# A change to a kernel

A Trainium2 kernel in raw Bass. Each change is traced through the code before it is run; then its result is given, and at the end why.

## The inputs

From the reference program:

~~~python
kernel_name = 'mk_decoder_preln_d2_seqx_r4_52ee72'
~~~

The reference program's inputs, by name, type and shape:

~~~text
x: float32 [2, 512, 512]
ctx_2048: float32 [2, 1024, 512]
L0_attn_Wq: float32 [512, 512]
L0_attn_Wk: float32 [512, 512]
L0_attn_Wv: float32 [512, 512]
L0_attn_Wo: float32 [512, 512]
L0_xattn_wq: float32 [512, 512]
L0_xattn_bq: float32 [512]
L0_xattn_wkv: float32 [1024, 512]
L0_xattn_bkv: float32 [1024]
L0_xattn_wp: float32 [512, 512]
L0_xattn_bp: float32 [512]
L0_ffn_wg: float32 [8, 512]
L0_ffn_w1: float32 [8, 512, 704]
L0_ffn_w2: float32 [8, 352, 512]
L1_attn_w_project: float32 [1536, 512]
L1_attn_w_out: float32 [512, 512]
L1_xattn_q_w: float32 [512, 2048]
L1_xattn_q_b: float32 [2048]
L1_xattn_k_w: float32 [512, 2048]
L1_xattn_k_b: float32 [2048]
L1_xattn_v_w: float32 [512, 2048]
L1_xattn_v_b: float32 [2048]
L1_xattn_ki_w: float32 [512, 2048]
L1_xattn_ki_b: float32 [2048]
L1_xattn_vi_w: float32 [512, 2048]
L1_xattn_vi_b: float32 [2048]
L1_xattn_o_w: float32 [2048, 512]
L1_xattn_o_b: float32 [512]
L1_xattn_nq_s: float32 [2048]
L1_xattn_nkt_s: float32 [2048]
L1_xattn_nki_s: float32 [2048]
L1_ffn_sw1: float32 [2, 512, 352]
L1_ffn_sb1: float32 [2, 352]
L1_ffn_sw2: float32 [2, 352, 512]
L1_ffn_sb2: float32 [2, 512]
L1_ffn_rw1: float32 [32, 512, 352]
L1_ffn_rb1: float32 [32, 352]
L1_ffn_rw2: float32 [32, 352, 512]
L1_ffn_rb2: float32 [32, 512]
L1_ffn_router_w: float32 [512, 32]
L1_ffn_router_b: float32 [32]
~~~

## The kernel

This version passes the check below. Parts that the changes do not touch are left out, as marked.

~~~python
from contextlib import ExitStack
import numpy as np
import concourse.bass as bass
from concourse import mybir
P = 128
B, S, D = 2, 512, 512
T = B * S
NT = T // P
KC = D // P
H = 16
DH = D // H
HPC = P // DH
CTX = 1024
# ... lines 14 to 19 left out
NIMG = 257
# ... lines 21 to 31 left out
X_AXIS = mybir.AxisListType.X
# ... lines 33 to 35 left out
    def sbuf(self, name, shape, dt=F32):
        return self.stack.enter_context(self.nc.sbuf_tensor(f"{self.name}_{name}", shape, dt))
    def sem(self, name):
        s = self.nc.alloc_semaphore(f"{self.name}_{name}")
        self.sems.append(s)
        return s
# ... lines 42 to 56 left out
            def _(sp):
                sp.dma_start(g.x[:, :, :], x.rearrange("(t p) d -> p t d", p=P)).then_inc(loaded, 16)
                sp.dma_start(g.ident[:, :], ident).then_inc(loaded, 16)
                sp.dma_start(g.ones[:, :], ones).then_inc(loaded, 16)
            @block.vector
            def _(dve):
                dve.wait_ge(loaded, 48)
                nc.vector.tensor_copy(g.ident16[:, :], g.ident[:, :]).then_inc(cast, 1)
                nc.vector.memset(g.ln_eps[:, :], LN_EPS).then_inc(cast, 1)
                nc.vector.memset(g.rms_eps[:, :], RMS_EPS).then_inc(cast, 1)
                dve.wait_ge(cast, 3)
def layer_norm(nc, g, name, turn=True, rows_dram=None, prefetch=None):
    with Stage(nc, name) as st:
# ... lines 70 to 75 left out
        rstd_done, normed, turned, copied = st.sem("rstd_done"), st.sem("normed"), st.sem("turned"), st.sem("copied")
        rows_stored = st.sem("rows_stored")
        with nc.Block() as block:
            if prefetch is not None:
                @block.sync
                def _(sp):
                    prefetch(sp)
            if rows_dram is not None:
                @block.sync
                def _(sp):
                    for half in range(2):
                        a, b = half * NT // 2, (half + 1) * NT // 2
                        sp.wait_ge(normed, b)
                        sp.dma_start(rows_dram[a * P:b * P, :].rearrange("(t p) d -> p t d", p=P),
                                     xn[:, a:b, :]).then_inc(rows_stored, 16)
                    sp.wait_ge(rows_stored, 32)
            @block.vector
            def _(dve):
# ... lines 94 to 101 left out
                for t in range(NT):
                    nc.vector.tensor_scalar(xn[:, t, :], g.x[:, t, :], mv[:, t, 0:1], rstd[:, t:t + 1],
                                            ALU.subtract, ALU.mult).then_inc(normed, 1)
            @block.scalar
            def _(act):
                act.wait_ge(mean_done, NT)
                nc.scalar.activation(std[:, :], mv[:, :, 1], ACT.Sqrt, bias=g.ln_eps[:, 0:1]).then_inc(std_done, 1)
                for t in range(NT if turn else 0):
                    act.wait_ge(turned, t + 1)
                    nc.scalar.activation(g.xt[:, :, t * P:(t + 1) * P],
                                         g.ps[:, t % 4, :].rearrange("p (k c) -> p k c", k=KC),
                                         ACT.Copy).then_inc(copied, 1)
            @block.tensor
            def _(pe):
                for t in range(NT if turn else 0):
                    pe.wait_ge(normed, t + 1)
# ... lines 118 to 121 left out
                                                 g.ident[:, :])
                    mm.then_inc(turned, 1)
def self_attention(nc, g, name, wqkv, wo, rope, mask):
# ... lines 125 to 131 stand in the diff
        wo_loaded = st.sem("wo_loaded")
        w = st.sbuf("w", [P, KC, 3 * D])
        w_loaded = [st.sem(f"w_loaded{n}") for n in range(3)]
# ... lines 135 to 140 left out
        with Stage(nc, name + "_proj") as pr:
            project_self(nc, g, pr, w, w_loaded, rope, qt, kt, v, wos, wo, wo_loaded, masks, mask)
        with Stage(nc, name + "_core") as co:
            attention_core(nc, g, co, qt, kt, v, ot, S // P, masks)
        with Stage(nc, name + "_out") as ou:
            made, added = ou.sem("made"), ou.sem("added")
            with nc.Block() as block:
                @block.tensor
                def _(pe):
                    pe.wait_ge(wo_loaded, 16)
                    for t in range(NT):
                        b, s = divmod(t * P, S)
                        if t >= 4:
                            pe.wait_ge(added, t - 3)
                        for k in range(KC):
                            mm = nc.tensor.matmul(g.ps[:, t % 4, :], ot[:, b * KC + k, s:s + P], wos[:, k, :],
# ... lines 157 to 159 left out
                def _(dve):
                    for t in range(NT):
                        dve.wait_ge(made, t + 1)
                        nc.vector.tensor_tensor(g.x[:, t, :], g.x[:, t, :], g.ps[:, t % 4, :],
                                                ALU.add).then_inc(added, 1)
def project_self(nc, g, st, w, w_loaded, rope, qt, kt, v, wos, wo, wo_loaded, masks, mask):
    made, copied = st.sem("made"), st.sem("copied")
    v_made, v_copied = st.sem("v_made"), st.sem("v_copied")
    units = [(c, b, dst, part) for part, dst in enumerate((qt, kt)) for c in range(KC) for b in range(B)]
    RAW = 3
    if rope:
        cos, sin, swap = st.sbuf("cos", [P, S]), st.sbuf("sin", [P, S]), st.sbuf("swap", [P, P])
# ... lines 172 to 178 stand in the diff
            if rope:
                sp.dma_start(cos[:, :], rope[0]).then_inc(r_loaded, 16)
                sp.dma_start(sin[:, :], rope[1]).then_inc(r_loaded, 16)
                sp.dma_start(swap[:, :], rope[2]).then_inc(r_loaded, 16)
            sp.dma_start(wos[:, :, :], wo.rearrange("(k p) n -> p k n", p=P)).then_inc(wo_loaded, 16)
            sp.dma_start(masks[:, :], mask).then_inc(wo_loaded, 16)
            sp.wait_ge(wo_loaded, 32)
        @block.tensor
        def _(pe):
            def swap_pairs(j):
                pe.wait_ge(copied, j + 1)
                if j == 0:
                    pe.wait_ge(r_loaded, 48)
# ... lines 192 to 195 left out
            for j, (c, b, dst, part) in enumerate(units):
# ... lines 197 to 200 left out
                for k in range(KC):
                    mm = nc.tensor.matmul(g.ps[:, j % 4, :], w[:, k, part * D + c * P:part * D + (c + 1) * P],
                                          g.xt[:, k, b * S:(b + 1) * S], start=(k == 0), stop=(k == KC - 1))
                mm.then_inc(made, 1)
                if rope and j >= 1:
                    swap_pairs(j - 1)
            if rope:
                swap_pairs(len(units) - 1)
            pe.wait_ge(w_loaded[2], 16)
            for t in range(NT):
                if t >= 2:
                    pe.wait_ge(v_copied, t - 1)
# ... lines 213 to 217 left out
        def _(act):
            for j, (c, b, dst, part) in enumerate(units):
                act.wait_ge(made, j + 1)
                if rope and j >= RAW:
                    act.wait_ge(cos_done, j - RAW + 1)
                    act.wait_ge(swapped, j - RAW + 1)
                out = raw[:, j % RAW, :] if rope else dst[:, b * KC + c, :]
                nc.scalar.activation(out, g.ps[:, j % 4, :], ACT.Copy,
                                     scale=DH ** -0.5 if part == 0 else 1.0).then_inc(copied, 1)
# ... lines 227 to 239 stand in the diff
                    if j >= 2:
                        pool.wait_ge(rotated, j - 1)
                    nc.gpsimd.tensor_tensor(rc[:, j % 2, :], raw[:, j % RAW, :], cos[:, :],
                                            ALU.mult).then_inc(cos_done, 1)
        if rope:
            @block.vector
            def _(dve):
                dve.wait_ge(r_loaded, 48)
                for j, (c, b, dst, part) in enumerate(units):
# ... lines 249 to 251 left out
                    dve.wait_ge(sin_done, j + 1)
                    dve.wait_ge(cos_done, j + 1)
                    nc.vector.tensor_tensor(dst[:, b * KC + c, :], rc[:, j % 2, :], rs[:, j % 2, :],
# ... lines 255 to 278 stand in the diff
    mask_done = st.sem("mask_done")
    max_made, max_done = st.sem("max_made"), st.sem("max_done")
# ... lines 281 to 512 stand in the diff
    NKT = CTX // P
# ... lines 514 to 520 stand in the diff
            project_cross0(nc, g, pr, xn, ctxt, wq, bq_cols, wkvt, bk_cols, bkv, wp, qt, kt, v, wpt, wp_scale)
        ot = qt
        with Stage(nc, name + "_core") as co:
            attention_core(nc, g, co, qt, kt, v, ot, NKT)
        with Stage(nc, name + "_out") as ou:
            output_cross0(nc, g, ou, ot, wpt, wp_scale, bp)
def project_cross0(nc, g, st, xn, ctxt, wq, bq_cols, wkvt, bk_cols, bkv, wp, qt, kt, v, wpt, wp_scale):
    NKT = CTX // P
    NCH = B * CTX // 512
    RING = 2
    w_rows = [qt[:, 0:KC, :], qt[:, KC:2 * KC, :]]
# ... lines 532 to 536 left out
    ctx = st.sbuf("ctx", [P, RING, KC, 512])
# ... lines 538 to 540 left out
    top = st.sbuf("top", [P, NT + 2 * KC])
# ... lines 542 to 547 left out
    bv = st.sbuf("bv", [P, D])
# ... lines 549 to 551 left out
    ctx_loaded = [st.sem(f"ctx_loaded{n}") for n in range(RING)]
    tops, scaled, inverted, shifted, clipped = (st.sem("tops"), st.sem("scaled"), st.sem("inverted"),
                                                st.sem("shifted"), st.sem("clipped"))
    ints = st.sem("ints")
# ... lines 556 to 562 stand in the diff
    jobs += [(w_rows[1][:, c, :], w_int[1][:, c, :], KC + NT + c) for c in range(KC)]
    NJ = len(jobs)
    def load_chunk(sp, n):
        sp.dma_start(ctx[:, n % RING, :, :], ctxt[:, n * 512:(n + 1) * 512].rearrange("(k p) n -> p k n", p=P)
                     ).then_inc(ctx_loaded[n % RING], 16)
    def load_first(sp):
# ... lines 569 to 572 left out
        sp.dma_start(bv[:, :], bkv[D:2 * D].partition_broadcast(P)).then_inc(b_loaded, 16)
        sp.dma_start(wkv[:, :, D:2 * D], wkvt[:, D:2 * D].rearrange("(k p) n -> p k n", p=P)).then_inc(wkv_loaded, 16)
        for n, src in enumerate((wq, wp)):
            sp.dma_start(w_rows[n][:, :, :], src.rearrange("(c p) n -> p c n", p=P)).then_inc(w_loaded[n], 16)
# ... lines 577 to 585 stand in the diff
                sp.wait_ge(k_made, KC * (n - RING + 1))
                sp.wait_ge(v_made, 4 * (n - RING + 1))
                load_chunk(sp, n)
        @block.vector
        def _(dve):
            def round_rows(first, n, group):
                for j in range(first, first + n):
                    nc.vector.tensor_reduce(top[:, j:j + 1], jobs[j][0], X_AXIS, ALU.max,
                                            apply_absolute_value=True).then_inc(tops, 1)
                dve.wait_ge(tops, first + n)
                nc.vector.tensor_scalar(scale[:, first:first + n], top[:, first:first + n], 1.0 / 127.0, 1e-8,
# ... lines 597 to 600 left out
                for j in range(first, first + n):
                    if j >= 2:
                        dve.wait_ge(ints, j - 1)
                    nc.vector.tensor_scalar(rounded[:, j % 2, :], jobs[j][0], inv[:, j:j + 1], ROUND, ALU.mult,
                                            ALU.add).then_inc(shifted, 1)
# ... lines 606 to 608 left out
            def values(n):
                for t in range(4):
# ... lines 611 to 620 stand in the diff
            dve.wait_ge(w_loaded[0], 16)
            round_rows(0, KC, 0)
            values(1)
            round_rows(KC, NT, 1)
            values(2)
# ... lines 626 to 629 left out
            values(3)
# ... lines 631 to 637 left out
            for j in range(2 * KC):
                c, b = divmod(j, B)
# ... lines 640 to 642 left out
                nc.vector.scalar_tensor_tensor(qs[:, j % 2, :], g.ps[:, j % 4, :], wq_scale[:, c:c + 1],
                                               xs_row[:, b * S:(b + 1) * S], ALU.mult, ALU.mult).then_inc(q_scaled, 1)
        @block.scalar
        def _(act):
# ... lines 647 to 653 left out
            def whole(first, n):
                for j in range(first, first + n):
                    act.wait_ge(clipped, j + 1)
                    nc.scalar.activation(jobs[j][1], rounded[:, j % 2, :], ACT.Copy, bias=-ROUND).then_inc(ints, 1)
            def turn(n, dst):
                act.wait_ge(turned, n + 1)
                nc.scalar.activation(dst, g.ps[:, 6 + n % 2, 0:256].bitcast(BF16).rearrange("p (k c) -> p k c", k=KC),
                                     ACT.Copy).then_inc(turned_done, 1)
# ... lines 662 to 675 left out
            for n in range(2):
                act.wait_ge(row_made, 4 * (n + 1))
                nc.scalar.activation(xs_row[:, n * 512:(n + 1) * 512], g.ps[:, 4 + n, :], ACT.Copy).then_inc(row_done, 1)
# ... lines 679 to 729 left out
def output_cross0(nc, g, st, ot, wpt, wp_scale, bp):
# ... lines 731 to 733 left out
    top, scale, inv = st.sbuf("top", [P, NT]), st.sbuf("scale", [P, NT]), st.sbuf("inv", [P, NT])
# ... lines 735 to 738 left out
    rows, tops, scaled, inverted = st.sem("rows"), st.sem("tops"), st.sem("scaled"), st.sem("inverted")
# ... lines 740 to 745 left out
        def _(sp):
            sp.dma_start(bps[:, :], bp.partition_broadcast(P)).then_inc(b_loaded, 16)
        @block.gpsimd
        def _(pool):
            pool.wait_ge(b_loaded, 16)
            for t in range(NT):
                nc.gpsimd.tensor_tensor(g.x[:, t, :], g.x[:, t, :], bps[:, :], ALU.add).then_inc(biased, 1)
# ... lines 753 to 829 left out
def router(nc, g, st, wr, bias, experts, top_k, gates, iota_e, pick, best):
# ... lines 831 to 833 left out
    top = st.sbuf("top", [P, NT])
    total, inv = st.sbuf("total", [P, NT]), st.sbuf("inv", [P, NT])
    at, atf = st.sbuf("at", [P, NT, 8], U32), st.sbuf("atf", [P, NT, 8])
# ... lines 837 to 839 left out
    loaded, made, exped, step = st.sem("loaded"), st.sem("made"), st.sem("exped"), st.sem("step")
# ... lines 841 to 845 left out
        def _(sp):
            sp.dma_start(w[:, :, :], wr.rearrange("(k p) e -> p k e", p=P)).then_inc(loaded, 16)
            sp.dma_start(iota[:, :], iota_e[0:experts].partition_broadcast(P)).then_inc(loaded, 16)
            if bias is not None:
                sp.dma_start(bs[:, :], bias.partition_broadcast(P)).then_inc(loaded, 16)
        @block.tensor
        def _(pe):
            pe.wait_ge(loaded, 32 if bias is None else 48)
            for t in range(NT):
                for k in range(KC):
                    mm = nc.tensor.matmul(g.ps[:, 0, t * experts:(t + 1) * experts], g.xt[:, k, t * P:(t + 1) * P],
                                          w[:, k, :], start=(k == 0), stop=(k == KC - 1))
            mm.then_inc(made, 1)
        @block.scalar
        def _(act):
            act.wait_ge(step, 3)
            nc.scalar.activation(logit[:, :, :], logit[:, :, :], ACT.Exp).then_inc(exped, 1)
# ... lines 863 to 899 left out
def shared_expert(nc, g, st, a, e, share, pool_work=None, top_k=0, add_picks=None, out=None):
# ... lines 901 to 912 left out
    with nc.Block() as block:
# ... lines 914 to 928 left out
            def _(pool):
                pool_work(pool, picks_added)
# ... lines 931 to 954 left out
        def _(act):
            act.wait_ge(w1_loaded, 32)
            for u in range(HU):
                half, f = divmod(u, NF)
                f0, fn = FCH[f]
                act.wait_ge(h_made, u + 1)
                nc.scalar.activation(ht[0:fn, f, half * 512:(half + 1) * 512], g.ps[0:fn, u % 4, :], ACT.Relu,
                                     bias=b1[0:fn, f:f + 1]).then_inc(h_done, 1)
        @block.vector
        def _(dve):
            def add(t):
# ... lines 966 to 984 left out
def place_tokens(nc, g, st, a, experts, top_k, pick, places, block_row, blocks, zeros_stored, table):
# ... lines 986 to 995 left out
    spread = st.sbuf("spread", [P, top_k, NT * experts])
    place = st.sbuf("place", [P, top_k * NT])
    past = st.sbuf("past", [1, blocks, experts])
    row = st.sbuf("row", [1, blocks])
    zeros = st.sbuf("zeros", [P, blocks])
    loaded, step, ranked, zeroed = st.sem("loaded"), st.sem("step"), st.sem("ranked"), st.sem("zeroed")
    with nc.Block() as block:
        @block.sync
        def _(sp):
            sp.dma_start(earlier[:, :], a["earlier"]).then_inc(loaded, 16)
            sp.dma_start(iota[:, :], a["iota"].partition_broadcast(P)).then_inc(loaded, 16)
            sp.wait_ge(zeroed, 1)
            sp.dma_start(table.rearrange("(p n) o -> p (n o)", p=P), zeros[:, :]).then_inc(zeros_stored, 16)
        @block.gpsimd
        def _(pool):
            nc.gpsimd.memset(zeros[:, :], 0.0).then_inc(zeroed, 1)
# ... lines 1012 to 1069 left out
def place_tokens_back(nc, g, st, table, blocks, scattered, top_k, index):
    rows = st.sbuf("rows", [blocks, P])
# ... lines 1072 to 1074 left out
        def _(sp):
            sp.wait_ge(scattered, 16 * top_k * NT)
            sp.dma_start(rows[:, :], table.rearrange("(n p) o -> n (p o)", p=P)).then_inc(loaded, 16)
        @block.tensor
        def _(pe):
            pe.wait_ge(loaded, 16)
            nc.tensor.transpose(g.ps[:, 0, 0:blocks], rows[:, :], g.ident[0:blocks, 0:blocks]).then_inc(turned, 1)
        @block.vector
        def _(dve):
            dve.wait_ge(turned, 1)
            nc.vector.tensor_copy(index[:, :], g.ps[:, 0, 0:blocks]).then_inc(done, 1)
            dve.wait_ge(done, 1)
def experts_by_block(nc, g, st, w1, w2, b1_cols, gated, blocks, block_row, index, rows_dram, y_dram):
# ... lines 1088 to 1122 left out
    with nc.Block() as block:
        @block.sync
        def _(sp):
            def step(i, s, first=False, last=False):
# ... lines 1127 to 1137 left out
        def _(pool):
            def put(i, s):
                nc.gpsimd.tensor_copy(idx[:, s:s + 1], index[:, bass.ds(R * i + s, 1)]).then_inc(idx_put, 1)
            def step(i, s, first=False, last=False):
# ... lines 1142 to 1154 left out
        def _(pe):
            def turn(i, s, free):
# ... lines 1157 to 1172 left out
            def step(i, s, first=False, last=False):
# ... lines 1174 to 1198 left out
        def _(act):
            def rows(i, s, free):
# ... lines 1201 to 1210 left out
            def step(i, s, first=False, last=False):
# ... lines 1212 to 1244 left out
        def _(dve):
# ... lines 1246 to 1251 left out
            def step(i, s, first=False, last=False):
# ... lines 1253 to 1268 left out
def combine(nc, g, st, top_k, places, best, y_dram, last=None):
    RING = 8
    rows = st.sbuf("rows", [P, RING, D])
# ... lines 1272 to 1294 left out
        def _(pool):
            gather(pool, added)
        @block.vector
        def _(dve):
            for t in range(NT):
                add_picks(dve, t, added)
# ... lines 1301 to 1330 left out
                def _(sp):
                    sp.dma_start(ids[:, :], a["ids"]).then_inc(ids_loaded, 16)
                    sp.wait_ge(ids_loaded, 16)
                @block.vector
                def _(dve):
                    nc.vector.memset(share[:, :], 1.0 / NSH).then_inc(set_, 1)
                    dve.wait_ge(set_, 1)
        def scatter(pool, _=None):
# ... lines 1339 to 1347 left out
                def _(pool):
                    scatter(pool)
# ... lines 1350 to 1364 left out
        def _(sp):
            sp.dma_start(b2[:, :], b2_rows).then_inc(loaded, 16)
# ... lines 1367 to 1379 left out
        def _(act):
            act.wait_ge(turned, 1)
            nc.scalar.activation(gt[:, :], g.ps[0:experts, 0:2, :].rearrange("p a n -> p (a n)"),
                                 ACT.Copy).then_inc(done, 1)
        @block.vector
        def _(dve):
            for t in range(NT):
                dve.wait_ge(made, t + 1)
                nc.vector.tensor_tensor(g.x[:, t, :], g.x[:, t, :], g.ps[:, 4 + t % 4, :], ALU.add).then_inc(added, 1)
def cross_attention1(nc, g, name, a):
    NKT = CTX // P
# ... lines 1391 to 1393 left out
    with Stage(nc, name) as st:
# ... lines 1395 to 1404 left out
        ot = st.sbuf("ot", [P, B * H, S])
# ... lines 1406 to 1414 left out
                def _(pool):
                    pool.wait_ge(o_loaded, 32)
                    for t in range(NT):
                        nc.gpsimd.tensor_tensor(g.x[:, t, :], g.x[:, t, :], bo[:, :], ALU.add).then_inc(biased, 1)
# ... lines 1419 to 1430 left out
                def _(dve):
                    for t in range(NT):
                        dve.wait_ge(made, t + 1)
                        dve.wait_ge(biased, t + 1)
                        nc.vector.tensor_tensor(g.x[:, t, :], g.x[:, t, :], g.ps[:, t % 4, :],
                                                ALU.add).then_inc(added, 1)
# ... lines 1437 to 1440 left out
def project_kq1(nc, g, st, a, ctx_high, ctx_low, k_dram, q_dram, rk, rq, k_scale):
    UH = 6
    EVEN = NIMG // 2 * 2
# ... lines 1444 to 1468 left out
    total, rooted, inverted, scaled = st.sem("total"), st.sem("rooted"), st.sem("inverted"), st.sem("scaled")
# ... lines 1470 to 1481 left out
    with nc.Block() as block:
# ... lines 1483 to 1520 left out
        def _(pe):
            def head(i, slot, first=False):
                h = 2 * i + slot
                pe.wait_ge(w_lows, h + 1)
                for u in range(UH):
# ... lines 1526 to 1532 left out
                    if u >= 4:
                        parts = [(2, x_high, x_low, u, 0, (u - 4) * S, (u - 3) * S)]
                    elif u in (0, 2):
                        parts = [(0, ctx_high, ctx_low, 6 + u // 2, 0, u * 512, u * 512 + EVEN + 2),
# ... lines 1537 to 1661 left out
def project_v1(nc, g, st, a, ctx_high, ctx_low, v_dram):
    NKT = CTX // P
    HG = 512 // DX
    NG = H // HG
    EDGE, REST = divmod(NIMG, P)
    assert REST == 1
    RING = 4
# ... lines 1669 to 1671 left out
    rows = g.xt[:, 0:2, :].rearrange("p k (a n) -> p (k a) n", n=512)
# ... lines 1673 to 1731 left out
        def _(act):
            for n in range(NG):
                if n >= 2:
                    act.wait_ge(made, UT * (n - 1))
                for m in range(2):
                    act.wait_ge(loaded[m], 32 * (n + 1))
                    nc.scalar.activation(w_high[n % 2][:, m, :, :], w[:, m, :, :], ACT.Copy).then_inc(w_highs, 1)
# ... lines 1739 to 1743 left out
        def _(pool):
            pool.wait_ge(w_lows, 2)
            for n in range(1, NG):
                for m in range(2):
                    split_low(pool, nc.gpsimd, n, m)
# ... lines 1749 to 1774 left out
def attention_core1(nc, g, st, a, k_dram, q_dram, v_dram, rk, rq, k_scale, ot, wo, bo, o_loaded):
    NKT, QB = CTX // P, S // P
    HP, U = 2, 2 * QB
    NI = B * H // HP
    NB = NI // B
    SB, SKEW, PR = 2, 3, 4
# ... lines 1781 to 1787 left out
    nmax, rsum, rinv = st.sbuf("nmax", [P, PR, 2]), st.sbuf("rsum", [P, PR, 2]), st.sbuf("rinv", [P, PR, 2])
# ... lines 1789 to 1791 left out
    scores = st.sem("scores")
    max_done = st.sem("max_done")
    exp_done = st.sem("exp_done")
# ... lines 1795 to 1977 left out
            def _(sp):
                sp.dma_start(out.rearrange("(t p) d -> p t d", p=P), g.x[:, :, :]).then_inc(stored, 16)
                sp.wait_ge(stored, 16)
# ... lines 1981 to 1986 left out
        g.xt = sb("normed", [P, KC, T])
        g.ident, g.ident16, g.ones = sb("identity", [P, P]), sb("identity16", [P, P], BF16), sb("all_ones", [P, P])
        g.ln_eps, g.rms_eps = sb("ln_eps", [P, 1]), sb("rms_eps", [P, 1])
        g.ps = stack.enter_context(nc.psum_tensor("ps", [P, 8, 512], F32))
# ... lines 1991 to 2065 left out
~~~

## The check

Each version is built for the chip and then run in the instruction-level simulator with its race detector on. The run must end, and the outputs must be finite and agree with the reference within bounds. A version can fail by a data race, a semaphore race, a deadlock, NaN or inf, wrong values, a read of memory that it has not written, or a refusal by the build. The simulator fills memory that was never written with NaN and refuses most reads of bytes that still belong to an earlier tile. The race detector takes semaphore waits and drains, with what follows from them, as order. Queue order serves between TensorE's matmuls and transposes, except in the row-tile case below; on another engine it does not order a compute instruction's write after an earlier compute instruction's read, whatever the distance. It also counts as data races, when nothing orders them, two engines on one PSUM bank and 32-partition quadrant, reads included; two matmuls from different row tiles of one tiling mode into one bank and quadrant; and two Pool instructions in which different Q7 cores both read or both write the same 16 partitions, the cores being counted from each operand's start partition. A wait on an engine's compute instruction covers its earlier compute instructions. Most reads of SBUF or PSUM bytes last written under another tensor's name are refused, padding included.

## Change 1, to the kernel above

~~~diff
--- before.py
+++ after.py
@@ -125,7 +125,7 @@
     with Stage(nc, name) as st:
         qt = st.sbuf("qt", [P, B * KC, S])
         kt = st.sbuf("kt", [P, B * KC, S])
-        v = st.sbuf("v", [P, B, S // P, H // 2, 3, DH])
+        v = st.sbuf("v", [P, B, S // P, D])
         ot = qt
         wos = st.sbuf("wo", [P, KC, D])
         masks = st.sbuf("mask", [P, P])
@@ -172,7 +172,7 @@
         raw, rc, rs = st.sbuf("raw", [P, RAW, S]), st.sbuf("rc", [P, 2, S]), st.sbuf("rs", [P, 2, S])
         swapped, cos_done, sin_done, rotated = (st.sem("swapped"), st.sem("cos_done"), st.sem("sin_done"),
                                                 st.sem("rotated"))
-    r_loaded, ones_put = st.sem("r_loaded"), st.sem("ones_put")
+    r_loaded = st.sem("r_loaded")
     with nc.Block() as block:
         @block.sync
         def _(sp):
@@ -227,13 +227,10 @@
             for t in range(NT):
                 b, kb = divmod(t, S // P)
                 act.wait_ge(v_made, t + 1)
-                nc.scalar.activation(v[:, b, kb, :, 0:3:2, :],
-                                     g.ps[:, 6 + t % 2, :].rearrange("p (c h d) -> p c h d", h=2, d=DH),
-                                     ACT.Copy).then_inc(v_copied, 1)
-        @block.gpsimd
-        def _(pool):
-            nc.gpsimd.memset(v[:, :, :, :, 1, :], 1.0).then_inc(ones_put, 1)
-            if rope:
+                nc.scalar.activation(v[:, b, kb, :], g.ps[:, 6 + t % 2, :], ACT.Copy).then_inc(v_copied, 1)
+        if rope:
+            @block.gpsimd
+            def _(pool):
                 pool.wait_ge(r_loaded, 48)
                 for j in range(len(units)):
                     pool.wait_ge(copied, j + 1)
@@ -255,24 +252,26 @@
                                             ALU.add).then_inc(rotated, 1)
 def attention_core(nc, g, st, qt, kt, v, ot, nkt, masks=None):
     causal = masks is not None
-    NI, NP, QB = B * KC, B * KC * HPC // 2, S // P
-    NK = nkt * P
-    KB = NK // S
-    SLOTS = 4
+    NI, QB = B * KC, S // P
+    KB = nkt * P // S
+    SLOTS = 3
     PB = 2 if causal else 1
-    RING = 8
+    STEPS = 2
     TERMS = ((0, 0), (1, 0), (0, 1))
     KR = len(TERMS) * DH
-    PACK = 16 * 2 * 2 * len(TERMS)
+    PACK = 16 * 2 * len(TERMS)
+    PCS = HPC * QB // 2 if causal else HPC * QB
+    EACH = -(-PCS // (nkt - 1))
     parts = [st.sbuf(f"parts{n}", [P, 2 + 2 * KB, S], F32R) for n in range(PB)]
-    packed = st.sbuf("packed", [P, SLOTS, 2, 1 + KB, S], F32R)
+    pq = st.sbuf("pq", [P, SLOTS, HPC, S], F32R)
+    pk = st.sbuf("pk", [P, SLOTS, HPC, KB * S], F32R)
+    parts_dram = nc.dram_tensor(st.name + "_parts_rows", (NI, P, 2 + 2 * KB, S), F32, kind="Internal").ap()
     probs = g.xt[:, :, :].rearrange("p k (a n) -> p (k a) n", n=S)
-    nmax = st.sbuf("nmax", [P, 2, 2 * QB])
-    rows = st.sbuf("rows", [2 * QB, 2, 2, P], F32R)
-    osb = st.sbuf("osb", [P, 2, S])
+    nmax = st.sbuf("nmax", [P, 2, HPC * QB])
+    rows = st.sbuf("rows", [HPC * QB, 2, 2, P], F32R)
     total = st.sbuf("total", [P, S])
     mask16 = st.sbuf("mask16", [P, P], BF16) if causal else None
-    high_done, low_done = st.sem("high_done"), st.sem("low_done")
+    high_done, low_done, spilled = st.sem("high_done"), st.sem("low_done"), st.sem("spilled")
     packed_in = [st.sem(f"packed_in{n}") for n in range(SLOTS)]
     rows_in = [st.sem(f"rows_in{n}") for n in range(2)]
     early_ones_done, late_ones_done = st.sem("early_ones_done"), st.sem("late_ones_done")
@@ -281,232 +280,233 @@
     row_turned, row_high, row_low = st.sem("row_turned"), st.sem("row_high"), st.sem("row_low")
     st_made, exp_done = st.sem("st_made"), st.sem("exp_done")
     pv_made, taken = st.sem("pv_made"), st.sem("taken")
-    spread = [st.sem(f"spread{n}") for n in range(2)]
     inverted, normed = st.sem("inverted"), st.sem("normed")
-    def high(u):
-        t = parts[u % PB]
+    def high(i):
+        t = parts[i % PB]
         return t[:, 0, :], t[:, 2:2 + KB, :].rearrange("p a n -> p (a n)")
-    def low(u):
-        t = parts[u % PB]
+    def low(i):
+        t = parts[i % PB]
         return t[:, 1, :], t[:, 2 + KB:2 + 2 * KB, :].rearrange("p a n -> p (a n)")
-    def piece_bank(j, n):
-        return 2 * (((nkt + 1) * j + n) % 2)
+    def piece_bank(i, m):
+        return 2 * (((PCS + 1) * i + m) % 2)
     def start_of(kb):
         return kb * P if causal else 0
     with nc.Block() as block:
         @block.sync
         def _(sp):
-            def pack(j):
-                u, s = j // 2, j % SLOTS
-                sp.wait_ge(low_done, 2 * u + 2)
-                if j >= SLOTS:
-                    sp.wait_ge(st_made, 2 * nkt * (j - SLOTS + 1))
-                t = parts[u % PB]
-                for h in range(2):
-                    a = (2 * (j % 2) + h) * DH
-                    for r, (qp, kp) in enumerate(TERMS):
-                        sp.dma_start(packed[r * DH:(r + 1) * DH, s, h, 0, :].bitcast(F32),
-                                     t[a:a + DH, qp, :].bitcast(F32)).then_inc(packed_in[s], 16)
-                        sp.dma_start(packed[r * DH:(r + 1) * DH, s, h, 1:1 + KB, :].bitcast(F32),
-                                     t[a:a + DH, 2 + KB * kp:2 + KB * (kp + 1), :].bitcast(F32)).then_inc(packed_in[s], 16)
-            def put_rows(j):
-                sp.wait_ge(row_low, j + 1)
+            def spill(i):
+                sp.wait_ge(low_done, 2 * i + 2)
+                sp.dma_start(parts_dram[i], parts[i % PB][:, :, :].bitcast(F32)).then_inc(spilled, 16)
+            def pack(i):
+                s = i % SLOTS
+                sp.wait_ge(spilled, 16 * (i + 1))
+                if i >= SLOTS:
+                    sp.wait_ge(st_made, HPC * nkt * (i - SLOTS + 1))
+                t = parts_dram[i].rearrange("(h p) a n -> p h a n", p=DH)
+                for r, (qp, kp) in enumerate(TERMS):
+                    sp.dma_start(pq[r * DH:(r + 1) * DH, s, :, :].bitcast(F32),
+                                 t[:, :, qp, :]).then_inc(packed_in[s], 16)
+                    sp.dma_start(pk[r * DH:(r + 1) * DH, s, :, :].bitcast(F32),
+                                 t[:, :, 2 + KB * kp:2 + KB * (kp + 1), :].rearrange("p h a n -> p h (a n)")
+                                 ).then_inc(packed_in[s], 16)
+            def put_rows(i):
+                sp.wait_ge(row_low, i + 1)
                 for n in range(2):
-                    for h in range(2):
-                        sp.dma_start(packed[KR + n:KR + n + 1, j % SLOTS, h, 0, :].bitcast(F32),
-                                     rows[h * QB:(h + 1) * QB, j % 2, n, :].bitcast(F32)).then_inc(rows_in[j % 2], 16)
-            def lay(j):
-                i = j // 2
-                sp.wait_ge(taken, j + 1)
-                if j % 2 == 0 and i >= 1:
-                    sp.wait_ge(normed, i)
-                for h in range(2):
-                    a = (2 * (j % 2) + h) * DH
-                    val, ones = (3 if h else 0) * DH, (1 + h) * DH
-                    sp.dma_start(ot[a:a + DH, i, :], osb[val:val + DH, j % 2, :]).then_inc(spread[j % 2], 16)
-                    sp.dma_start(total[a:a + DH, :], osb[ones:ones + DH, j % 2, :]).then_inc(spread[j % 2], 16)
-            for j in range(SLOTS):
-                pack(j)
+                    sp.dma_start(pq[KR + n:KR + n + 1, i % SLOTS, :, :].bitcast(F32),
+                                 rows[:, i % 2, n, :].bitcast(F32)).then_inc(rows_in[i % 2], 16)
+            spill(0)
+            spill(1)
+            pack(0)
+            pack(1)
             put_rows(0)
-            for j in range(NP):
-                if j >= 1 and j + SLOTS - 1 < NP:
-                    pack(j + SLOTS - 1)
-                if j + 1 < NP:
-                    put_rows(j + 1)
-                if j >= 1:
-                    lay(j - 1)
-            lay(NP - 1)
-            for n in range(2):
-                sp.wait_ge(spread[n], 64 * NP // 2)
+            for i in range(NI):
+                if i + SLOTS - 1 < NI:
+                    spill(i + SLOTS - 1)
+                    pack(i + SLOTS - 1)
+                if i + 1 < NI:
+                    put_rows(i + 1)
         @block.tensor
         def _(pe):
-            def piece(j, n):
-                s, bank = j % SLOTS, piece_bank(j, n)
-                if n == 0:
-                    pe.wait_ge(packed_in[s], PACK * (j // SLOTS + 1))
-                    if j >= 1:
-                        pe.wait_ge(max_done, nkt * j)
-                elif n == 1:
-                    if j >= 1:
-                        pe.wait_ge(row_low, j)
+            def piece(i, m):
+                s, bank = i % SLOTS, piece_bank(i, m)
+                if m == 0:
+                    pe.wait_ge(packed_in[s], PACK * (i // SLOTS + 1))
+                    if i >= 1:
+                        pe.wait_ge(max_done, PCS * i)
+                elif m == 1:
+                    if i >= 1:
+                        pe.wait_ge(row_low, i)
                 else:
-                    pe.wait_ge(max_done, nkt * j + n - 1)
+                    pe.wait_ge(max_done, PCS * i + m - 1)
                 if causal:
-                    w = (n + 1) * P
+                    pair, qb = divmod(m, QB)
+                    w = (qb + 1) * P
                     for h in range(2):
-                        nc.tensor.matmul(g.ps[:, bank + h, 0:w], packed[0:KR, s, h, 0, n * P:(n + 1) * P],
-                                         packed[0:KR, s, h, 1, 0:w], start=True, stop=False)
-                        mm = nc.tensor.matmul(g.ps[:, bank + h, n * P:w], g.ident16[:, :], mask16[:, :], start=False,
+                        nc.tensor.matmul(g.ps[:, bank + h, 0:w], pq[0:KR, s, 2 * pair + h, qb * P:w],
+                                         pk[0:KR, s, 2 * pair + h, 0:w], start=True, stop=False)
+                    for h in range(2):
+                        mm = nc.tensor.matmul(g.ps[:, bank + h, qb * P:w], g.ident16[:, :], mask16[:, :], start=False,
                                               stop=True)
                 else:
-                    h, qb = divmod(n, QB)
+                    h, qb = divmod(m, QB)
                     for a in range(KB):
-                        mm = nc.tensor.matmul(g.ps[:, bank + a, :], packed[0:KR, s, h, 0, qb * P:(qb + 1) * P],
-                                              packed[0:KR, s, h, 1 + a, :], start=True, stop=True)
+                        mm = nc.tensor.matmul(g.ps[:, bank + a, :], pq[0:KR, s, h, qb * P:(qb + 1) * P],
+                                              pk[0:KR, s, h, a * S:(a + 1) * S], start=True, stop=True)
                 mm.then_inc(max_made, 1)
-            def turn(j):
-                pe.wait_ge(max_done, nkt * (j + 1))
-                nc.tensor.transpose(g.ps[0:2 * QB, piece_bank(j, nkt), 0:P], nmax[:, j % 2, :],
+            def turn(i):
+                pe.wait_ge(max_done, PCS * (i + 1))
+                nc.tensor.transpose(g.ps[0:HPC * QB, piece_bank(i, PCS), 0:P], nmax[:, i % 2, :],
                                     g.ident[:, :]).then_inc(row_turned, 1)
-            def scores(j, kb, h):
-                s, e = j % SLOTS, 2 * (nkt * j + kb) + h
-                if kb == 0 and h == 0:
-                    pe.wait_ge(rows_in[j % 2], 64 * (j // 2 + 1))
-                if e >= 2:
-                    pe.wait_ge(exp_done, e - 1)
-                a = start_of(kb)
-                c = kb % QB * P
-                mm = nc.tensor.matmul(g.ps[:, 4 + h, a:S], packed[0:KR + 2, s, h, 1 + kb // QB, c:c + P],
-                                      packed[0:KR + 2, s, h, 0, a:S], start=True, stop=not causal)
+            def scores(i, kb, pair):
+                s, a = i % SLOTS, start_of(kb)
+                if kb == 0 and pair == 0:
+                    pe.wait_ge(rows_in[i % 2], 32 * (i // 2 + 1))
+                for h in (2 * pair, 2 * pair + 1):
+                    e = HPC * (nkt * i + kb) + h
+                    if e >= 2:
+                        pe.wait_ge(exp_done, e - 1)
+                    mm = nc.tensor.matmul(g.ps[:, 4 + h % 2, a:S], pk[0:KR + 2, s, h, kb * P:(kb + 1) * P],
+                                          pq[0:KR + 2, s, h, a:S], start=True, stop=not causal)
+                    if not causal:
+                        mm.then_inc(st_made, 1)
                 if causal:
-                    mm = nc.tensor.matmul(g.ps[:, 4 + h, a:a + P], mask16[:, :], g.ident16[:, :], start=False, stop=True)
-                mm.then_inc(st_made, 1)
-            def values(j, kb):
-                e, a = 2 * (nkt * j + kb), start_of(kb)
-                pe.wait_ge(exp_done, e + 2)
-                if kb == 0 and j >= 2:
-                    pe.wait_ge(taken, j - 1)
-                for h in range(2):
-                    nc.tensor.matmul(g.ps[2 * h * DH:2 * (h + 1) * DH, 6 + j % 2, a:S],
-                                     v[:, j // (H // 2), kb, j % (H // 2), h:h + 2, :].rearrange("p a d -> p (a d)"),
-                                     probs[:, (e + h) % RING, a:S], start=(kb == 0),
-                                     stop=(kb == nkt - 1)).then_inc(pv_made, 1)
+                    for h in (2 * pair, 2 * pair + 1):
+                        nc.tensor.matmul(g.ps[:, 4 + h % 2, a:a + P], mask16[:, :], g.ident16[:, :], start=False,
+                                         stop=True).then_inc(st_made, 1)
+            def values(i, kb):
+                step, a = nkt * i + kb, start_of(kb)
+                b, c = divmod(i, KC)
+                pe.wait_ge(exp_done, HPC * step + HPC)
+                if kb == 0 and i >= 1:
+                    pe.wait_ge(taken, 2 * i)
+                for h in range(HPC):
+                    nc.tensor.matmul(g.ps[h * DH:(h + 1) * DH, 6, a:S], v[:, b, kb, c * P + h * DH:c * P + (h + 1) * DH],
+                                     probs[:, HPC * (step % STEPS) + h, a:S], start=(kb == 0), stop=(kb == nkt - 1))
+                for h in range(HPC):
+                    mm = nc.tensor.matmul(g.ps[h * DH:(h + 1) * DH, 7, a:S], g.ones[:, 0:DH],
+                                          probs[:, HPC * (step % STEPS) + h, a:S], start=(kb == 0), stop=(kb == nkt - 1))
+                mm.then_inc(pv_made, 1)
             if causal:
                 pe.wait_ge(mask_done, 1)
-            for n in range(nkt):
-                piece(0, n)
+            for m in range(PCS):
+                piece(0, m)
             turn(0)
-            for n in range(nkt):
-                piece(1, n)
             pe.wait_ge(early_ones_done, 1)
             pe.wait_ge(late_ones_done, 1)
-            for j in range(NP):
+            for i in range(NI):
                 for kb in range(nkt):
-                    scores(j, kb, 0)
-                    scores(j, kb, 1)
-                    if kb == 0 and j + 1 < NP:
-                        turn(j + 1)
+                    ahead = range(min(PCS, EACH * kb), min(PCS, EACH * (kb + 1))) if i + 1 < NI else ()
+                    if i == 0:
+                        for m in ahead:
+                            piece(i + 1, m)
+                    scores(i, kb, 0)
+                    if i > 0:
+                        for m in ahead:
+                            piece(i + 1, m)
+                    if kb == nkt - 1 and i + 1 < NI:
+                        turn(i + 1)
+                    scores(i, kb, 1)
                     if kb >= 1:
-                        values(j, kb - 1)
-                    elif j >= 1:
-                        values(j - 1, nkt - 1)
-                    if j + 2 < NP:
-                        piece(j + 2, kb)
-            values(NP - 1, nkt - 1)
+                        values(i, kb - 1)
+                    elif i >= 1:
+                        values(i - 1, nkt - 1)
+            values(NI - 1, nkt - 1)
         @block.scalar
         def _(act):
-            def high_parts(u):
-                if u >= PB:
-                    for j in (2 * (u - PB), 2 * (u - PB) + 1):
-                        act.wait_ge(packed_in[j % SLOTS], PACK * (j // SLOTS + 1))
-                for x, hi in zip((qt, kt), high(u)):
-                    nc.scalar.activation(hi, x[:, u, :], ACT.Copy).then_inc(high_done, 1)
-            def row(j):
-                act.wait_ge(row_turned, j + 1)
-                if j >= 2:
-                    act.wait_ge(rows_in[j % 2], 64 * (j // 2))
-                nc.scalar.activation(rows[:, j % 2, 0, :], g.ps[0:2 * QB, piece_bank(j, nkt), 0:P],
+            def high_parts(i):
+                if i >= PB:
+                    act.wait_ge(spilled, 16 * (i - PB + 1))
+                for x, hi in zip((qt, kt), high(i)):
+                    nc.scalar.activation(hi, x[:, i, :], ACT.Copy).then_inc(high_done, 1)
+            def row(i):
+                act.wait_ge(row_turned, i + 1)
+                if i >= 2:
+                    act.wait_ge(rows_in[i % 2], 32 * (i // 2))
+                nc.scalar.activation(rows[:, i % 2, 0, :], g.ps[0:HPC * QB, piece_bank(i, PCS), 0:P],
                                      ACT.Copy).then_inc(row_high, 1)
-            def exp(j, kb, h):
-                e, a = 2 * (nkt * j + kb) + h, start_of(kb)
-                act.wait_ge(st_made, e + 1)
-                if e >= RING:
-                    act.wait_ge(pv_made, e - RING + 1)
-                nc.scalar.activation(probs[:, e % RING, a:S], g.ps[:, 4 + h, a:S], ACT.Exp).then_inc(exp_done, 1)
-            def take(j):
-                act.wait_ge(pv_made, 2 * nkt * (j + 1))
-                if j >= 2:
-                    act.wait_ge(spread[j % 2], 64 * (j // 2))
-                nc.scalar.activation(osb[:, j % 2, :], g.ps[:, 6 + j % 2, :], ACT.Copy).then_inc(taken, 1)
+            def exp(i, kb, h):
+                step, a = nkt * i + kb, start_of(kb)
+                act.wait_ge(st_made, HPC * step + h + 1)
+                if step >= STEPS:
+                    act.wait_ge(pv_made, step - STEPS + 1)
+                nc.scalar.activation(probs[:, HPC * (step % STEPS) + h, a:S], g.ps[:, 4 + h % 2, a:S],
+                                     ACT.Exp).then_inc(exp_done, 1)
+            def take(i):
+                act.wait_ge(pv_made, nkt * (i + 1))
+                if i >= 1:
+                    act.wait_ge(normed, i)
+                nc.scalar.activation(total[:, :], g.ps[:, 7, :], ACT.Copy).then_inc(taken, 1)
+                nc.scalar.activation(ot[:, i, :], g.ps[:, 6, :], ACT.Copy).then_inc(taken, 1)
             high_parts(0)
             high_parts(1)
             row(0)
-            for j in range(NP):
+            for i in range(NI):
                 for kb in range(nkt):
-                    exp(j, kb, 0)
-                    exp(j, kb, 1)
-                    if kb == 0 and j + 1 < NP:
-                        row(j + 1)
-                    if kb == 1 and j >= 1:
-                        take(j - 1)
-                    if kb == nkt // 2 and j % 2 == 0 and j // 2 + 2 < NI:
-                        high_parts(j // 2 + 2)
-            take(NP - 1)
+                    exp(i, kb, 0)
+                    exp(i, kb, 1)
+                    if kb == nkt - 1 and i + 1 < NI:
+                        row(i + 1)
+                    exp(i, kb, 2)
+                    exp(i, kb, 3)
+                    if kb == 0 and i >= 1:
+                        take(i - 1)
+                    if kb == nkt // 2 and i + 2 < NI:
+                        high_parts(i + 2)
+            take(NI - 1)
         @block.gpsimd
         def _(pool):
-            def low_parts(u):
-                pool.wait_ge(high_done, 2 * u + 2)
-                for x, hi, lo in zip((qt, kt), high(u), low(u)):
-                    nc.gpsimd.tensor_tensor(lo, x[:, u, :], hi, ALU.subtract).then_inc(low_done, 1)
+            def low_parts(i):
+                pool.wait_ge(high_done, 2 * i + 2)
+                for x, hi, lo in zip((qt, kt), high(i), low(i)):
+                    nc.gpsimd.tensor_tensor(lo, x[:, i, :], hi, ALU.subtract).then_inc(low_done, 1)
             low_parts(0)
             low_parts(1)
             pool.wait_ge(low_done, 4)
-            nc.gpsimd.memset(packed[KR:KR + 2, 2:4, :, 1:1 + KB, :].bitcast(F32), 1.0).then_inc(late_ones_done, 1)
+            nc.gpsimd.memset(pk[KR:KR + 2, 1:SLOTS, :, :].bitcast(F32), 1.0).then_inc(late_ones_done, 1)
             pool.wait_ge(late_ones_done, 1)
-            for u in range(2, NI):
-                low_parts(u)
+            for i in range(2, NI):
+                low_parts(i)
         @block.vector
         def _(dve):
-            def top(j, n):
-                bank = piece_bank(j, n)
-                dve.wait_ge(max_made, nkt * j + n + 1)
-                if n == 0 and j >= 2:
-                    dve.wait_ge(row_turned, j - 1)
+            def top(i, m):
+                bank = piece_bank(i, m)
+                dve.wait_ge(max_made, PCS * i + m + 1)
+                if m == 0 and i >= 2:
+                    dve.wait_ge(row_turned, i - 1)
                 if causal:
-                    nc.vector.tensor_reduce(nmax[:, j % 2, n:2 * QB:QB], g.ps[:, bank:bank + 2, 0:(n + 1) * P], X_AXIS,
-                                            ALU.max, negate=True).then_inc(max_done, 1)
+                    pair, qb = divmod(m, QB)
+                    at = 2 * pair * QB + qb
+                    nc.vector.tensor_reduce(nmax[:, i % 2, at:at + QB + 1:QB], g.ps[:, bank:bank + 2, 0:(qb + 1) * P],
+                                            X_AXIS, ALU.max, negate=True).then_inc(max_done, 1)
                 else:
-                    nc.vector.tensor_reduce(nmax[:, j % 2, n:n + 1],
+                    nc.vector.tensor_reduce(nmax[:, i % 2, m:m + 1],
                                             g.ps[:, bank:bank + 2, :].rearrange("p a n -> p (a n)"), X_AXIS,
                                             ALU.max, negate=True).then_inc(max_done, 1)
-            def row(j):
-                dve.wait_ge(row_high, j + 1)
-                nc.vector.tensor_tensor(rows[:, j % 2, 1, :], g.ps[0:2 * QB, piece_bank(j, nkt), 0:P],
-                                        rows[:, j % 2, 0, :], ALU.subtract).then_inc(row_low, 1)
+            def row(i):
+                dve.wait_ge(row_high, i + 1)
+                nc.vector.tensor_tensor(rows[:, i % 2, 1, :], g.ps[0:HPC * QB, piece_bank(i, PCS), 0:P],
+                                        rows[:, i % 2, 0, :], ALU.subtract).then_inc(row_low, 1)
             def norm(i):
-                for n in range(2):
-                    dve.wait_ge(spread[n], 64 * (i + 1))
+                dve.wait_ge(taken, 2 * i + 1)
                 nc.vector.reciprocal(total[:, :], total[:, :]).then_inc(inverted, 1)
                 dve.wait_ge(inverted, i + 1)
+                dve.wait_ge(taken, 2 * i + 2)
                 nc.vector.tensor_tensor(ot[:, i, :], ot[:, i, :], total[:, :], ALU.mult).then_inc(normed, 1)
             if causal:
                 nc.vector.tensor_copy(mask16[:, :], masks[:, :]).then_inc(mask_done, 1)
-            nc.vector.memset(packed[KR:KR + 2, 0:2, :, 1:1 + KB, :].bitcast(F32), 1.0).then_inc(early_ones_done, 1)
-            for n in range(nkt):
-                top(0, n)
+            nc.vector.memset(pk[KR:KR + 2, 0:1, :, :].bitcast(F32), 1.0).then_inc(early_ones_done, 1)
+            for m in range(PCS):
+                top(0, m)
             row(0)
-            for n in range(nkt):
-                top(1, n)
-            for j in range(NP):
-                if j + 2 < NP:
-                    top(j + 2, 0)
-                if j + 1 < NP:
-                    row(j + 1)
-                if j + 2 < NP:
-                    for n in range(1, nkt):
-                        top(j + 2, n)
-                if j % 2 == 0 and j >= 2:
-                    norm(j // 2 - 1)
+            for i in range(NI):
+                for m in range(PCS if i + 1 < NI else 0):
+                    top(i + 1, m)
+                    if m == PCS // 2 and i >= 1:
+                        norm(i - 1)
+                if i + 1 < NI:
+                    row(i + 1)
+                elif i >= 1:
+                    norm(i - 1)
             norm(NI - 1)
 def cross_attention0(nc, g, name, ctxt, wq, bq_cols, wkvt, bk_cols, bkv, wp, bp):
     xn = g.xt[:, :, :].rearrange("p k (a d) -> p (k a) d", d=D)
@@ -514,7 +514,7 @@
     with Stage(nc, name) as st:
         qt = st.sbuf("qt", [P, B * KC, S])
         kt = st.sbuf("kt", [P, B * KC, CTX])
-        v = st.sbuf("v", [P, B, NKT, H // 2, 3, DH])
+        v = st.sbuf("v", [P, B, NKT, D])
         wpt = st.sbuf("wpt", [P, KC, D], BF16)
         wp_scale = st.sbuf("wp_scale", [P, KC])
         with Stage(nc, name + "_proj") as pr:
@@ -556,7 +556,6 @@
     turned, turned_done = st.sem("turned"), st.sem("turned_done")
     diag_done, row_made, row_done = st.sem("diag_done"), st.sem("row_made"), st.sem("row_done")
     q_made, q_scaled, q_done, bias_done = st.sem("q_made"), st.sem("q_scaled"), st.sem("q_done"), st.sem("bias_done")
-    ones_put = st.sem("ones_put")
     k_made, k_done, v_made, v_done = st.sem("k_made"), st.sem("k_done"), st.sem("v_made"), st.sem("v_done")
     jobs = [(w_rows[0][:, c, :], w_int[0][:, c, :], c) for c in range(KC)]
     jobs += [(xn[:, t, :], x_int[:, t, :], KC + t) for t in range(NT)]
@@ -577,9 +576,6 @@
         load_chunk(sp, 1)
     layer_norm(nc, g, st.name + "_ln", turn=False, prefetch=load_first)
     with nc.Block() as block:
-        @block.gpsimd
-        def _(pool):
-            nc.gpsimd.memset(v[:, :, :, :, 1, :], 1.0).then_inc(ones_put, 1)
         @block.sync
         def _(sp):
             for n in range(RING, NCH):
@@ -611,10 +607,7 @@
                     m = 4 * n + t
                     b, kb = divmod(m, NKT)
                     dve.wait_ge(v_made, m + 1)
-                    nc.vector.tensor_tensor(v[:, b, kb, :, 0:3:2, :],
-                                            g.ps[:, 4 + m % 2, :].rearrange("p (c h d) -> p c h d", h=2, d=DH),
-                                            bv[:, :].rearrange("p (c h d) -> p c h d", h=2, d=DH),
-                                            ALU.add).then_inc(v_done, 1)
+                    nc.vector.tensor_tensor(v[:, b, kb, :], g.ps[:, 4 + m % 2, :], bv[:, :], ALU.add).then_inc(v_done, 1)
             dve.wait_ge(b_loaded, 48)
             nc.vector.tensor_scalar(bqss[:, :], bqs[:, :], DH ** -0.5, None, ALU.mult).then_inc(bias_done, 1)
             values(0)
~~~

### Trace

1. The hunks, in order.
 - Self `v` becomes `[P, B, S // P, D]`; the ones column and `ones_put` go, and the Pool block of `project_self` exists only under `rope`.
 - The `v` copy writes `v[:, b, kb, :]` from banks 6 and 7.
 - `attention_core` goes from head pairs to whole chunks: `SLOTS=3`, `STEPS=2`, `PCS`, `EACH`, `pq`, `pk`, DRAM tensor `parts_dram`, semaphore `spilled`; `osb` and `spread` go.
 - Every engine's program in the core is rewritten: scores in banks 4 and 5, pieces in 0 to 3, values in 6, sums in 7.
 - Cross `v` becomes `[P, B, NKT, D]`; its Pool memset and `ones_put` go, and `values` adds `bv` flat.

2. Do removed signals leave waits? `ones_put` is waited on in no printed line. All `spread` waits sit in removed lines. `v[:, b, kb, :]` is written whole by 512 columns per `t`, and is read as `v[:, b, kb, c * P + h * DH:...]`, at most column 512. Closed.

3. Space. Printed globals: x 16384, xt 16384, identities and ones 1280, eps 8, about 34056 bytes. Self: qt, kt, v 49152, wos 8192, masks 512, w 24576; core: parts 16384, pq 24576, pk 24576, nmax 128, rows 2048, total 2048, mask16 256. The sum is about 186500. Cross: qt 16384, kt 32768, v 32768, wpt 4096, wp_scale 16; core: parts 12288, pq 24576, pk 49152, nmax 128, rows 2048, total 2048. That is 34056 + 86032 + 90240 = 210328. The Trainium skill's SBUF page gives about 208 KiB usable, so about 2,500 bytes remain. Globals in omitted lines could matter, but the printed ones fit.

4. Layout through DRAM. `parts_dram[i]` is `[128, 2+2*KB, 512]`; `"(h p) a n -> p h a n"` gives `[32, 4, a, n]`. `t[:, :, qp, :]` is `[32, 4, 512]`, as is the `pq` target; the `pk` source is `[32, 4, KB*512]`. The partition side steps only in dim 0. Six DMAs add 96, and `PACK = 16 * 2 * 3 = 96`. `put_rows` moves `rows` `[16, 128]` into `[1, 4, 512]`, 2048 elements each. Row `h*QB+qb` lands at head h, column `qb*128`, which is the order of `nmax`. Causal `at:at+QB+1:QB` for pair 1, qb 3 is 11 and 15, inside 16. Closed.

5. Piece banks. `PCS` is 8 or 16, so the bank parity is that of i+m. `piece(i,0)` reuses the bank of `piece(i-1,PCS-1)`, closed by `max_done, PCS * i`. `piece(i,1)` reuses the bank of `turn(i-1)`, closed by `row_low, i`, which follows `row_high`. For m=5, `max_done, PCS*i+4` covers piece 3. `turn(i)` waits for all maxima. `nmax` half i%2 is rewritten after `row_turned, i - 1`. Closed.

6. Scores and values. Scores e waits `exp_done, e - 1`, so exp e-2 has left that bank. In causal form the two open groups sit in banks 4 and 5, so neither start flag clears the other. Values write quadrants of bank 6 with K=128, one row tile, and `start` once per quadrant at kb 0 over all 512 columns. Sums do the same in bank 7. `probs` index `HPC*(step%2)+h` is at most 7; step 2 waits `pv_made, 1`. `values(1,0)` waits `taken, 2`, which is both copies of `take(0)`. `take(1)` waits `normed, 1` before rewriting `total`. `norm` waits `taken, 2*i+1`, then `inverted` and `taken, 2*i+2`. Closed.

7. Deadlock? SP at i=0 does `spill(2)`, needing `low_done` 6 from `high_parts(2)`, which ACT reaches at i=0, kb=nkt//2. That depends on `put_rows(0)`, issued before the loop. `put_rows(1)` follows and feeds `scores(1,0,0)`. At i=1 the vector engine stops in `norm(0)` after piece 4 (8 in cross). TensorE needs only pieces 0 to 2 before `scores(1,0,1)` and `values(0,nkt-1)`, so `take(0)` can run. At i=7 no pieces remain and `norm(6)`, `norm(7)` follow. No cycle.

8. Slot reuse. `pack(3)` waits `st_made, HPC * nkt`, all readers of slot 0. `put_rows(3)` comes later on SP. The ones rows 96 and 97 of `pk` are set by DVE for slot 0 and Pool for 1 and 2, before TensorE's two waits. Packs write rows 0 to 95 only. `put_rows(2)` follows `row_low` 3, whose ACT part waited `rows_in[0], 32`, so that count is unmixed. The new `ot` write comes after the packs and hence after both split reads of `qt[:, i, :]`. Closed.

9. `spilled` is one semaphore for every spill. Can two be in flight at an intermediate wait? SP issues `spill(0)`, `spill(1)`, then `pack(0)` with `sp.wait_ge(spilled, 16 * (i + 1))`, meaning 16.
 - Cross, `PB=1`: `high_parts(1)` waits `spilled, 16`, and `spill(1)` needs `low_done` 4 behind it. The first spill has landed before the second is issued. Safe.
 - Causal, `PB=2`: `high_parts(1)` skips the wait because `1 >= PB` is false. `low_parts(1)` depends only on `high_done` 4. So `spill(1)` is issued on `low_done` 4 with nothing requiring `spill(0)` to have finished.

10. Does queue order on SP rescue it? The Trainium skill's DMA page says completion is not FIFO per issuing engine, and that two DMAs in flight sharing one semaphore can fill each other's count. The wait for 16 in `pack(0)` can therefore be met by increments of `spill(1)`, while `parts_dram[0]` is incomplete. The reads of `parts_dram[0]` that follow have no other guard. `pack(1)` waits for 32, both spills, and is sound. Later, `spill(2)` comes after that wait, and each later pack waits before the next spill. So the fault is confined to the first wait of each causal core.

11. Weighing. Banks, slots and loop order close; cross space is tight but fits by the printed sum. The fault is the wait for `spilled` 16 with two unordered increments of 16 in the self attention. The unguarded DRAM read is its consequence; the ambiguous wait itself comes first. The forecast is a report on the semaphore. The remaining doubt is whether the detector treats the two same-queue spills as ordered, for which no stated rule gives support.

Verdict before the run: it fails with a semaphore race (chance of passing: 27 in 100).

### Result

The version failed with a semaphore race.

~~~text
SemaphoreRace: SP (I-645) waits for semaphore $106 sa0_core_spilled >= 16, which can be met by SP (I-641) (incremented it to 16) and also by SP (I-643) (incremented it to 32): on hardware the wait may pass after either.
~~~

## Trying a fix

Steps 9 and 10 found this: `sa0_core_spilled >= 16` is the wait in `pack(0)`, I-641 fits `spill(0)` and I-643 `spill(1)`. The second spill must follow that wait. Moving `pack(0)` ahead of `spill(1)` supplies the order without another semaphore.

~~~diff
--- before.py
+++ after.py
@@ -316,6 +316,6 @@
                                  rows[:, i % 2, n, :].bitcast(F32)).then_inc(rows_in[i % 2], 16)
             spill(0)
+            pack(0)
             spill(1)
-            pack(0)
             pack(1)
             put_rows(0)
~~~

Every spill now follows a wait for all earlier ones, which also covers the waits in `high_parts`. No count or space changes. `pack(0)` needs only `low_done` 2 and its own spill, so no cycle appears; with `PB = 1`, `high_parts(1)` still follows `spill(0)`. The remaining risk is a second fault in the rewritten core, hidden because the first self attention stopped the run; the traced banks and slots close, so passing is likely. Chance of passing: 85 in 100.

The patched version passed the check.

The pass confirms that no other fault the check looks for was hidden behind the first; the patched version was not run on a chip. The patch cures the fault and keeps the change, giving up the overlap of the first two spills in the causal core. "The second spill must follow that wait" holds only while one semaphore counts both spills, the wait asks for less than their full total, and no other wait puts the second spill after the first has landed, as one does in the cross core. No other printed place needs mending.

## Why change 1 failed

The deciding rule is in the message, and the Trainium skill's DMA page agrees: when two DMAs in flight share a semaphore, a wait for the first one's count can be filled by increments of the second, and completion is not FIFO per issuing engine. Sharing with a wait for the full total, as the six packing DMAs do on `packed_in[s]`, is sound. Before the change there was no spill: `pack` copied straight from `parts` after a wait on `low_done`. On a chip the failing version would be exposed too: the packing DMAs could read stale DRAM and give wrong scores (not run).

The trace in hindsight. Step 9 decided it, by seeing that `PB=2` lets both spills be outstanding, and step 10 tied that to the wait for 16. Rechecked: 186504 bytes for self, 210328 for cross with about 2,500 left, `PACK` 96, `EACH` 3 in both cores. Step 10 does not name ACT's own wait for 16 in `high_parts(2)`. In the failing version it comes after exps that depend on `put_rows(0)`, which SP issues after `pack(1)` has waited for 32, so "confined to the first wait" holds. The DRAM read named in step 11 is cured by the same repair. The pass of the patched version settles, for the check, the space doubt of step 3, which rested partly on left-out globals, and the removed waits of step 2. The message of the failing run settles step 11's doubt whether same-queue spills count as ordered: they do not.

To carry over. When a change adds a DMA stage that counts on one semaphore, check for each buffer depth whether a second DMA can be issued before the wait for the first one's count. Here the single-buffered core was safe and the double-buffered one was not.
